# A change to a kernel

A Trainium2 kernel in raw Bass. Each change is traced through the code before it is run; then its result is given, and at the end why.

## The inputs

From the reference program:

~~~python
kernel_name = 'mk_metaformer_d1_conv_nchw2048_r4_c02cf1'
_drawn_inputs = setup_inputs
def setup_inputs(seed: int=0):
    np.random.seed(seed)
    _w = jnp.asarray
    def _rec_inputs():
        import jax
        import jax.numpy as jnp
        _gk = jax.random.key(seed)
        x = -0.0002221 + 1 * jax.random.normal(jax.random.fold_in(_gk, 1), (16, 512, 24, 8), jnp.float32)
        return x
    x = _rec_inputs()
    def _L0_conv_setup():
        import jax, jax.numpy as jnp
        from jax import lax
        import numpy as np
        B, C, H, W = (16, 512, 24, 8)
        CR = C // 8
        key = jax.random.key(seed)
        k1, k2, k3, k4 = jax.random.split(key, 4)
        x = jax.random.normal(k1, (B, C, H, W), dtype=jnp.float32)
        fc1_w = jax.random.normal(k2, (CR, C), dtype=jnp.float32) * (1.0 / np.sqrt(C))
        fc2_w = jax.random.normal(k3, (C, CR), dtype=jnp.float32) * (1.0 / np.sqrt(CR))
        sa_w = jax.random.normal(k4, (1, 2, 7, 7), dtype=jnp.float32) * 0.1
        return {'x': x, 'fc1_w': fc1_w, 'fc2_w': fc2_w, 'sa_w': sa_w}
    _L0_conv_all = _L0_conv_setup()
    _L0_conv_in = {k: v for k, v in _L0_conv_all.items() if k in ('fc1_w', 'fc2_w', 'sa_w')}
    del _L0_conv_all
    def _L0_ffn_setup():
        import jax, jax.numpy as jnp
        import numpy as np
        EPS = 1e-05
        def _bitlinear(x, w):
            rms = jax.lax.rsqrt(jnp.maximum(jnp.mean(w * w), EPS))
            w_quant = jnp.clip(jnp.round(w * rms), -1.0, 1.0) / rms
            w_quant = jax.lax.stop_gradient(w_quant - w) + w
            scale = 127.0 / jnp.maximum(jnp.max(jnp.abs(x), axis=-1, keepdims=True), EPS)
            x_quant = jnp.clip(jnp.round(x * scale), -128.0, 127.0) / scale
            x_quant = jax.lax.stop_gradient(x_quant - x) + x
            return jnp.einsum('bsd,fd->bsf', x_quant, w_quant)
        key = jax.random.key(seed)
        k1, k2, k3 = jax.random.split(key, 3)
        n_embd, d_ff = (512, 2048)
        B, S = (4, 512)
        x = jax.random.normal(k1, (B, S, n_embd), dtype=jnp.float32)
        w1 = jax.random.normal(k2, (d_ff, n_embd), dtype=jnp.float32) * 0.02
        w2 = jax.random.normal(k3, (n_embd, d_ff), dtype=jnp.float32) * 0.02
        return {'x': x, 'w1': w1, 'w2': w2}
    _L0_ffn_all = _L0_ffn_setup()
    _L0_ffn_in = {k: v for k, v in _L0_ffn_all.items() if k in ('w1', 'w2')}
    del _L0_ffn_all
    return {'x': x, 'L0_conv_fc1_w': _L0_conv_in['fc1_w'], 'L0_conv_fc2_w': _L0_conv_in['fc2_w'], 'L0_conv_sa_w': _L0_conv_in['sa_w'], 'L0_ffn_w1': _L0_ffn_in['w1'], 'L0_ffn_w2': _L0_ffn_in['w2']}
def setup_inputs(seed=0):
    import zlib
    import numpy as np
    out = dict(_drawn_inputs(seed))
    spreads = {}
    factors = {}
    for name, (base, spread) in spreads.items():
        noise = np.random.default_rng([zlib.crc32(name.encode()), seed]).standard_normal(out[name].shape)
        drawn = base * np.exp(spread * noise) if base else spread * noise
        out[name] = jnp.asarray(drawn.astype(out[name].dtype))
    for name, factor in factors.items():
        out[name] = (out[name] * factor).astype(out[name].dtype)
    return out
~~~

## The kernel

This version passes the check below. Parts that the changes do not touch are left out, as marked.

~~~python
import concourse.bass as bass
from concourse import mybir
from contextlib import ExitStack
def metaformer_kernel(nc, x, fc1_w, fc2_w, sa_w, w1, w2, out):
    f32, f16, bf16 = mybir.dt.float32, mybir.dt.float16, mybir.dt.bfloat16
    ALU, ACT, AX = mybir.AluOpType, mybir.ActivationFunctionType, mybir.AxisListType
    B, C, H, W = x.shape
    F = w1.shape[0]
    J = fc1_w.shape[0]
    KS = sa_w.shape[2]
    HALO = KS // 2
    P = 128
    IMG = H * W
    TOK = 2 * IMG
    NT = TOK // P
    NC = C // P
    NF = F // P
    FB = F // 512
    NP = B // 2
    ROWS = P // W
# ... lines 21 to 24 left out
    MAGIC = 1.5 * 2 ** 23 + 0x6600
# ... lines 26 to 28 left out
    with ctx:
# ... lines 30 to 33 left out
        def sem(name):
            return ctx.enter_context(nc.semaphore(name))
        w1_room = sb("w1_room", [P, NF * C])
        w1_raw = w1_room[:, :].rearrange("p (k c) -> p k c", c=C)
        w2_raw = sb("w2_raw", [P, NC, F])
# ... lines 39 to 47 left out
        w_rms = sb("w_rms", [P, 2])
# ... lines 49 to 95 left out
        ca_tanh = sb("ca_tanh", [P, NC, 2])
        ca = sb("ca", [P, NC, 2])
        ca_r1 = sb("ca_r1", [P, NC, 2])
        ca_split = sb("ca_split", [P, NC, 2, 3], bf16)
# ... lines 100 to 117 left out
        ps_t = [pb(f"ps_t{i}", [P, 1024], f16) for i in range(2)]
        ps_o = pb("ps_o", [P, 512])
        front = [pb(f"front{i}", [P, 512]) for i in range(2)]
        small = pb("small", [P, 512])
        front16 = [b[:, :].bitcast(f16) for b in front]
        h_start = [ps_h[0][:, :], ps_h[1][:, :], ps_h[0][:, :], ps_h[1][:, :]]
        h_loop = [ps_h[0][:, :], ps_h[1][:, :], ps_t[0][:, :].bitcast(f32), ps_t[1][:, :].bitcast(f32)]
        fc1_ps = small[0:J, 16:20]
        fc2_ps = small[:, 32:32 + 2 * NC].rearrange("p (k i) -> p k i", i=2)
        conv_ps = small[:, 48:48 + 3 * NT].rearrange("p (o j) -> p o j", j=3)
        ms_ps = ps_o[:, 4 * P - 2:4 * P]
        ROW_COLS = 3 * 2 * W
        BAND_ROWS = ROWS + 2 * HALO
        PER_BANK = 512 // ROW_COLS
        band_ps = [(0, PER_BANK, ps_h[0][:, 0:PER_BANK * ROW_COLS]),
                   (PER_BANK, PER_BANK, ps_h[1][:, 0:PER_BANK * ROW_COLS]),
                   (2 * PER_BANK, BAND_ROWS - 2 * PER_BANK,
                    small[:, 256:256 + (BAND_ROWS - 2 * PER_BANK) * ROW_COLS])]
        caT_ps = small[:, 128:128 + C // 2].bitcast(bf16)
        x_loaded = [sem(f"x_loaded{i}") for i in range(2)]
        w1_loaded = [sem(f"w1_loaded{i}") for i in range(4)]
        w2_loaded = [sem(f"w2_loaded{i}") for i in range(4)]
        fc_loaded = sem("fc_loaded")
        taps_loaded = sem("taps_loaded")
        out_stored = [sem(f"out_stored{i}") for i in range(2)]
        consts_ready = sem("consts_ready")
        masks_ready = sem("masks_ready")
# ... lines 145 to 147 left out
        fc_ready = sem("fc_ready")
# ... lines 149 to 152 left out
        band_ready = sem("band_ready")
        squares_done = sem("squares_done")
        w_sum_ready = sem("w_sum_ready")
# ... lines 156 to 163 stand in the diff
        w_unit_ready = sem("w_unit_ready")
        vector_step = sem("vector_step")
        pool_step = sem("pool_step")
# ... lines 167 to 177 left out
        fc2_done = sem("fc2_done")
# ... lines 179 to 207 left out
        class Pair:
            def __init__(self, c):
                self.c, self.par = c, c % 2
            def at(self, k, more=0):
                return k * self.c + more
            def half(self, k, more=0):
                return k * (self.c // 2) + more
            def plus(self, d):
                return Pair(self.c + d)
        class Tile:
            def __init__(self, pair, s):
                self.pair, self.s = pair.plus(s // NT), s % NT
                self.par = (self.pair.par * NT + self.s) % 2
                self.third = self.s % 3
            def at(self, k=1, more=0):
# ... lines 223 to 235 stand in the diff
        def weight_block(k, n, m):
            return (m // 2, 2 * n + m % 2) if k == 0 else (n // 2, n % 2 * 8 + m)
        def weight_dst(k, n):
# ... lines 239 to 241 left out
        def weight_src(k, n):
            return ps_t[n % 2][:, :].rearrange("p (a b) -> p a b", b=2 * P if k == 0 else P)
        def quarter(k, raw, i):
            return raw[:, 4 * i:4 * i + 4, :] if k == 0 else raw[:, i, :]
        OUT_BANK, V1_BANK, XQ_BANK, X_BANK, CA_BANK = [0, 1, 0], [1, 0, 0, 0], [1, 1, 0], [0, 1, 1], [0, 1, 1]
        def wait_all(eng, pairs):
            for semaphore, value in pairs:
                wait(eng, semaphore, value)
# ... lines 250 to 254 left out
        def _(sp):
            def load_x(pair):
                wait(sp, x_turned, pair.at(NT, -NT))
                for i in range(2):
                    sp.dma_start(x_in[pair.par][:, :, i * IMG:(i + 1) * IMG],
                                 x_v[pair.at(2, i)]).then_inc(x_loaded[pair.par], 16)
            def store_out(pair):
                for i in range(2):
                    wait(sp, out_ready, pair.at(NT, 2 + i))
# ... lines 264 to 269 stand in the diff
                last = min(KS - 1, wi + HALO)
# ... lines 271 to 282 stand in the diff
                wait(sp, o_done, tile.at(1, -1))
                for half in range(2):
                    wait(sp, g16_ready, tile.at(2, half + 1))
                    sp.dma_start_transpose(hq[tile.par][:, half * NF // 2:(half + 1) * NF // 2, :],
                                           g16[tile.par][:, half * F // 2:(half + 1) * F // 2]
                                           ).then_inc(h_turned[tile.par][half], 16)
            turn_h(Tile(Pair(0), 0))
            for c in range(NP):
                turn_h(Tile(Pair(c), 1))
                if c > 0:
                    store_out(Pair(c - 1))
                if c < NP - 3:
                    load_x(Pair(c + 3))
                turn_h(Tile(Pair(c), 2))
                if c < NP - 1:
                    turn_h(Tile(Pair(c + 1), 0))
            store_out(Pair(NP - 1))
            for par in range(2):
                sp.wait_ge(out_stored[par], 32 * NP // 2 + 32)
        @block.gpsimd
        def _(pool):
# ... lines 304 to 323 left out
                               base=-3, pattern=[[0, IMG]], channel_multiplier=1).then_inc(consts_ready, 1)
            pool.memset(band[:, :, :, :, :], 0.0).then_inc(band_zeroed, 1)
            pool.memset(band_mid[:, :, :, :, :], 0.0).then_inc(band_zeroed, 1)
# ... lines 327 to 337 stand in the diff
                def mark(self, ins):
                    self.done += 1
                    ins.then_inc(pool_step, 1)
# ... lines 341 to 344 left out
            def rstd(out_ap, tmp, var, eps, n, signal):
                chain.link(pool.tensor_scalar(tmp, var, eps, 1.0, ALU.add, ALU.mult))
                pool.tensor_tensor(out_ap, tmp, half_pow[:, 0:n], ALU.pow).then_inc(signal, 1)
            def normalise1(pair, *tiles):
                cols = slice(tiles[0], tiles[-1] + 1)
                wait(pool, stats1_ready, pair.at(NT, tiles[-1] + 1))
                chain.link(pool.tensor_scalar(ve1[:, cols], mv1[:, cols, 1], LN_EPS1, 1.0, ALU.add, ALU.mult))
                chain.mark(pool.tensor_tensor(rs1[:, cols], ve1[:, cols], half_pow[:, cols], ALU.pow))
                chain.link(pool.tensor_scalar(minus_mean[:, cols], mv1[:, cols, 0], -1.0, 0.0, ALU.mult, ALU.add))
                wait(pool, v1_turned, pair.at(NC))
                wait(pool, scaled, pair.at(NT))
                for s in tiles:
                    pool.tensor_scalar(v1[:, s, :], xt[pair.par][:, s, :], minus_mean[:, s:s + 1], rs1[:, s:s + 1],
                                       ALU.add, ALU.mult).then_inc(normed, 1)
# ... lines 359 to 362 left out
            def round_x(tile):
                wait(pool, q1_ready, tile.at(1, 1))
                c = cen[tile.par]
                pool.tensor_scalar(c[:, :], c[:, :], q1[tile.par][:, 0:1], MAGIC, ALU.mult, ALU.add).then_inc(cen_rounded, 1)
# ... lines 367 to 369 left out
                pool.tensor_scalar(s1[tile.pair.par][:, tile.s:tile.s + 1], lim1[:, :], w_unit[:, 0:1], 1.0,
                                   ALU.mult, ALU.mult).then_inc(s1_ready, 1)
            def round_g(tile):
                wait(pool, q2_ready, tile.at(1, 1))
                for half in range(2):
                    part = g[tile.par][:, half * F // 2:(half + 1) * F // 2]
                    pool.tensor_scalar(part, part, q2[tile.par][:, 0:1], MAGIC, ALU.mult, ALU.add).then_inc(g_rounded, 1)
                if tile.at() == 0:
                    pool.wait_ge(w_unit_ready, 2)
                wait(pool, res_ready, tile.at(1, -2))
                pool.tensor_scalar(s2[tile.third][:, :], lim127[:, :], w_unit[:, 1:2], 1.0,
# ... lines 381 to 394 stand in the diff
            round_g(Tile(Pair(0), 1))
            normalise1(Pair(2), 0, 1, 2)
            def body(pair, attend, normalise, turn):
                for s in range(NT):
# ... lines 399 to 401 left out
                    if turn and s == NT - 1:
                        normalise1(pair.plus(3), 0)
                    if normalise or s < NT - 2:
                        round_g(Tile(pair, s + 2))
                if turn:
                    normalise1(pair.plus(3), 1, 2)
            for c in range(NP):
                body(Pair(c), c < NP - 2, c < NP - 1, c < NP - 3)
        @block.scalar
        def _(act):
# ... lines 412 to 417 left out
            def copy_x(tile, bank):
                wait(act, x_turned, tile.at(1, 1))
                wait(act, q1_ready, tile.at(1, 1 - 2 * NT))
                copy(xt[tile.pair.par][:, tile.s, :], front[bank][:, :], xt_ready)
            def token_mean(pair, k, bank):
                wait(act, max_ready, pair.at(NC, k + 1))
                if k == 0:
                    wait(act, fc1_done, pair.at(1))
                for i in range(2):
                    wait(act, mean_ready, pair.at(2 * NC, 2 * k + i - 1))
                    copy(junk_m[:, i, :], front[bank][:, i * IMG:(i + 1) * IMG], mean_ready, scale=1.0 / IMG,
                         accum_out=pooled[:, k, 2 + i:3 + i])
            def gate_channels(pair):
                wait(act, fc2_done, pair.at(1, 1))
                wait(act, ca_ready, pair.at(1))
                copy(ca_tanh[:, :, :], fc2_ps, ca_tanh_ready, ACT.Tanh, scale=0.5)
            def copy_caT(pair):
                wait(act, ca_turned, pair.at(1, 1))
                wait(act, ca_spread, pair.at(NT))
                copy(caT[:, :], caT_ps[0:6, :], caT_ready)
            def sum_channels(tile):
                wait(act, scaled, tile.at(1, 1))
                wait(act, stat_ready, tile.pair.at(1, -1))
                wait(act, summed, tile.at())
                copy(junk_p[:, :], pv[tile.pair.par][:, tile.s, :], summed, scale=1.0 / C,
                     accum_out=ch_stat[tile.pair.par][:, tile.s, 0:1])
            def gate_tokens(pair):
                wait(act, conv_sum_ready, pair.at(1, 1))
                copy(sg_tanh[pair.par][:, :], conv_sum[:, :], sg_tanh_ready, ACT.Tanh, scale=0.5)
            def copy_xq(tile, bank):
                wait(act, xq_turned, tile.at(1, 1))
                wait(act, h_done, tile.at(FB, FB - NT * FB))
                copy(xq[tile.pair.par][:, tile.s, :, :],
                     front16[bank][:, 0:C].rearrange("p (k q) -> p k q", k=NC), xq_ready, bias=-F16_ZERO)
            def gelu(tile, gate=None, banks=h_loop, blocks=range(FB)):
                wait(act, s1_ready, tile.at(1, 1))
                for b in blocks:
                    if b == 0 and gate:
                        gate_tokens(gate)
                    wait(act, h_done, tile.at(FB, b + 1))
                    copy(g[tile.par][:, b * 512:(b + 1) * 512], banks[b], g_ready, ACT.Gelu,
                         scale=s1[tile.pair.par][:, tile.s:tile.s + 1])
            def pack_g(tile, out_tile=None, out_bank=None):
                if tile.at() < 2:
                    act.wait_ge(w_turned, 10)
                for half in range(2):
                    cols = slice(half * F // 2, (half + 1) * F // 2)
                    wait(act, g_rounded, tile.at(2, half + 1))
                    wait(act, h_turned[tile.par][half], tile.turns(-1))
# ... lines 467 to 469 left out
            def copy_out(tile, bank):
                wait(act, res_turned, tile.at(1, 1))
# ... lines 472 to 482 stand in the diff
                for n in banks:
                    act.wait_ge(w_turned, 8 * k + n + 1)
                    copy(weight_dst(k, n), weight_src(k, n), w_copied_s, ACT.Tanh, scale=16.0,
                         bias=sharp_bias[:, 0:1])
            pair0, pair1, pair2 = Pair(0), Pair(1), Pair(2)
            for s in range(NT):
                copy_x(Tile(pair0, s), s % 2)
            act.wait_ge(fc_turned, 1)
# ... lines 491 to 536 stand in the diff
                gelu(Tile(pair, 2), nxt if normalise else None)
                pack_g(Tile(pair, 1), Tile(pair.plus(-1), 2) if pair.c > 0 else None, OUT_BANK[0])
                if attend:
                    token_mean(att, 0, V1_BANK[0])
                    token_mean(att, 1, V1_BANK[1])
                if normalise:
                    copy_xq(Tile(nxt, 0), XQ_BANK[0])
                if attend:
                    token_mean(att, 2, V1_BANK[2])
                if normalise:
                    gelu(Tile(nxt, 0))
                pack_g(Tile(pair, 2), Tile(pair, 0), OUT_BANK[1])
                if attend:
                    token_mean(att, 3, V1_BANK[3])
                if normalise:
                    copy_xq(Tile(nxt, 1), XQ_BANK[1])
                if attend:
                    gate_channels(att)
                if turn:
                    copy_x(Tile(fresh, 0), X_BANK[0])
                    copy_x(Tile(fresh, 1), X_BANK[1])
                if normalise:
                    gelu(Tile(nxt, 1), blocks=(0, 1, 2))
                if attend:
                    copy_caT(att)
                if normalise:
                    gelu(Tile(nxt, 1), blocks=(3,))
                    pack_g(Tile(nxt, 0))
                if attend:
                    sum_channels(Tile(att, 0))
                copy_out(Tile(pair, 1), OUT_BANK[2])
                if attend:
                    sum_channels(Tile(att, 1))
                    sum_channels(Tile(att, 2))
                if normalise:
                    copy_xq(Tile(nxt, 2), XQ_BANK[2])
                if turn:
                    copy_x(Tile(fresh, 2), X_BANK[2])
# ... lines 575 to 578 left out
        def _(dve):
# ... lines 580 to 589 left out
                def wait(self):
                    dve.wait_ge(vector_step, self.done)
            chain = Chain()
            link = chain.link
            def stats1(pair, *tiles):
                channel_stats(pair, *tiles)
                aggregate(pair, *tiles)
            def channel_stats(pair, *tiles):
                for s in tiles:
                    wait(dve, xt_ready, pair.at(NT, s + 1))
                    chain.mark(dve.bn_stats(st1[:, s, :], xt[pair.par][:, s, :]))
# ... lines 601 to 605 left out
            def token_max(pair, k, bank):
                wait(dve, v1_turned, pair.at(NC, k + 1))
                if k == 0:
                    wait(dve, fc1_done, pair.at(1))
                dve.tensor_reduce(pooled[:, k, 0:2], front[bank][:, 0:TOK].rearrange("p (i t) -> p i t", i=2),
                                  AX.X, ALU.max).then_inc(max_ready, 1)
            def hidden(pair):
                wait(dve, fc1_done, pair.at(1, 1))
                wait(dve, fc2_done, pair.at(1))
                link(dve.tensor_scalar(hid_r[:, :], fc1_ps, 0.0, None, ALU.max))
                dve.tensor_tensor(hid[:, :], hid_r[:, 0:2], hid_r[:, 2:4], ALU.add).then_inc(hid_ready, 1)
# ... lines 617 to 625 left out
            def scale_channels(tile, bank):
                wait(dve, ca_spread, tile.at(1, 1))
                wait(dve, normed, tile.at(1, 1))
                dve.tensor_tensor_reduce(out=pv[tile.pair.par][:, tile.s, :], in0=v1[:, tile.s, :],
                                         in1=front[bank][:, :], scale=1.0, scalar=-3.0e38, op0=ALU.mult,
                                         op1=ALU.max, accum_out=ch_stat[tile.pair.par][:, tile.s, 1:2]
                                         ).then_inc(scaled, 1)
# ... lines 633 to 642 left out
            def sum_conv(pair):
                wait(dve, conv_done, pair.at(1, 1))
                wait(dve, sg_tanh_ready, pair.at(1))
                dve.tensor_reduce(conv_sum[:, :], conv_ps, AX.X, ALU.add).then_inc(conv_sum_ready, 1)
# ... lines 647 to 649 left out
            def add_attention(tile):
# ... lines 651 to 655 left out
                link(dve.scalar_tensor_tensor(t_tile, pv[par][:, s, :], sg[par][:, s:s + 1],
                                              xt[par][:, s, :], ALU.mult, ALU.add))
# ... lines 658 to 660 left out
            def centre(tile):
# ... lines 662 to 669 left out
                link(dve.tensor_scalar(lim1[:, :], amax1[:, :], r, EPS, ALU.mult, ALU.max))
                link(dve.reciprocal(rec1[:, :], lim1[:, :]))
                wait(dve, cen_rounded, tile.at(1, -1))
                dve.tensor_scalar(q1[tile.par][:, :], rec1[:, :], r, 127.0, ALU.mult, ALU.mult).then_inc(q1_ready, 1)
            def hidden_max(tile, i):
                wait(dve, g_ready, tile.at(FB, (i + 1) * FB // 2))
                if tile.at() < 2:
                    dve.wait_ge(eps_ready, 2)
                first = tile.par * GSTEP
                chain.mark(dve.tensor_reduce(amax2[:, i:i + 1],
                                             w1_room[:, first + i * F // 2:first + (i + 1) * F // 2 + i], AX.X,
                                             ALU.max, apply_absolute_value=True))
            def hidden_scale(tile):
                chain.wait()
                wait(dve, s2_ready, tile.at())
                link(dve.tensor_scalar(lim127[:, :], amax2[:, 0:1], amax2[:, 1:2], 1.0 / 127.0, ALU.max, ALU.mult))
                wait(dve, g_rounded, tile.at(2, -2))
                dve.reciprocal(q2[tile.par][:, :], lim127[:, :]).then_inc(q2_ready, 1)
            def add_ffn(tile):
                wait(dve, o_done, tile.at(1, 1))
# ... lines 690 to 713 stand in the diff
                link(dve.reciprocal(w_unit[:, k:k + 1], w_rms[:, k:k + 1]))
                dve.tensor_scalar(w_unit[:, k:k + 1], w_unit[:, k:k + 1], 1.0 / 127.0, None,
                                  ALU.mult).then_inc(w_unit_ready, 1)
            def copy_weights(k, banks):
                for n in banks:
                    dve.wait_ge(w_turned, 8 * k + n + 1)
                    dst = weight_dst(k, n)
                    dve.tensor_scalar(dst, weight_src(k, n), F16_ZERO - 1, F16_ZERO + 1, ALU.max,
                                      ALU.min).then_inc(w_clipped, 1)
                    dve.wait_ge(w_clipped, copied(k, n)[1])
                    dve.tensor_scalar(dst, dst, -F16_ZERO, None, ALU.add).then_inc(w_copied_v, 1)
# ... lines 725 to 734 left out
            def make_bands():
# ... lines 736 to 743 left out
                for lo, hi, parts in ((0, H - ROWS, slice(0, SPLIT)), (H - ROWS, ROWS, slice(SPLIT, P))):
                    dve.tensor_copy(mid_v[parts, :, lo:hi, :],
                                    band_v[parts, :, ROWS + lo:ROWS + hi, :]).then_inc(band_ready, 1)
            dve.memset(inv_n[:, :], 1.0 / (F * C)).then_inc(masks_ready, 1)
# ... lines 748 to 804 stand in the diff
                nxt, att, fresh = pair.plus(1), pair.plus(2), pair.plus(3)
                if pair.c > 0:
                    add_ffn(Tile(pair.plus(-1), 2))
                if normalise:
                    token_gate(nxt)
                    add_attention(Tile(nxt, 0))
                    centre(Tile(nxt, 0))
                if attend:
                    token_max(att, 0, V1_BANK[0])
                hidden_max(Tile(pair, 2), 0)
                if attend:
                    token_max(att, 1, V1_BANK[1])
                hidden_max(Tile(pair, 2), 1)
                hidden_scale(Tile(pair, 2))
                if attend:
                    token_max(att, 2, V1_BANK[2])
                add_ffn(Tile(pair, 0))
                if normalise:
                    add_attention(Tile(nxt, 1))
                    centre(Tile(nxt, 1))
                if attend:
                    token_max(att, 3, V1_BANK[3])
                if normalise:
                    hidden_max(Tile(nxt, 0), 0)
                    hidden_max(Tile(nxt, 0), 1)
                if attend:
                    hidden(att)
                if normalise:
                    hidden_scale(Tile(nxt, 0))
                add_ffn(Tile(pair, 1))
                if normalise:
                    add_attention(Tile(nxt, 2))
                if attend:
                    split_gate(att)
                if normalise:
                    centre(Tile(nxt, 2))
                    hidden_max(Tile(nxt, 1), 0)
                if attend:
                    scale_channels(Tile(att, 0), CA_BANK[0])
# ... lines 844 to 866 left out
        def _(pe):
            def turn_x(tile, bank, freed):
                wait(pe, x_loaded[tile.pair.par], tile.pair.half(32, 32))
                wait_all(pe, freed)
                for k in range(NC):
                    last = pe.transpose(front[bank][:, tile_cols(k)], x_in[tile.pair.par][:, k, tile_cols(tile.s)],
                                        id32[:, :])
                last.then_inc(x_turned, 1)
                return [(xt_ready, tile.at(1, 1))]
            def turn_v1(pair, k, bank, freed):
                wait(pe, normed, pair.at(NT, NT))
                wait_all(pe, freed)
                for s in range(NT):
                    last = pe.transpose(front[bank][:, tile_cols(s)], v1[:, s, tile_cols(k)], id32[:, :])
                last.then_inc(v1_turned, 1)
                return [(mean_ready, pair.at(2 * NC, 2 * k + 2))]
            def fc1(pair):
                wait(pe, max_ready, pair.at(NC, NC))
                wait(pe, mean_ready, pair.at(2 * NC, 2 * NC))
# ... lines 886 to 906 left out
            def conv(pair):
# ... lines 908 to 917 left out
            def turn_xq(tile, bank, freed):
                wait(pe, cen_rounded, tile.at(1, 1))
                wait_all(pe, freed)
                q = low_halves(cen[tile.par][:, :])
                for k in range(NC):
                    last = pe.transpose(front16[bank][:, tile_cols(k)], q[:, tile_cols(k)], id16[:, :])
                last.then_inc(xq_turned, 1)
                return [(xq_ready, tile.at(1, 1))]
            def ffn_in(tile, banks=h_loop, blocks=range(FB)):
                wait(pe, xq_ready, tile.at(1, 1))
                if banks is h_start:
# ... lines 929 to 931 left out
                for b in blocks:
                    wait(pe, g_ready, tile.at(FB, before[b]))
                    for k in range(NC):
                        last = pe.matmul(banks[b], xq[tile.pair.par][:, tile.s, k, :],
                                         w1T[:, k, b * 512:(b + 1) * 512], start=(k == 0), stop=(k == NC - 1))
                    last.then_inc(h_done, 1)
            def ffn_out(tile, quarters):
                for i in quarters:
                    wait(pe, h_turned[tile.par][i // 2], tile.turns())
# ... lines 941 to 947 left out
            def turn_res(tile, bank, freed):
                wait(pe, res_ready, tile.at(1, 1))
                wait_all(pe, freed)
                for k in range(NC):
# ... lines 952 to 954 left out
            def weight_mean(k):
                pe.wait_ge(w_sum_ready, k + 1)
                pe.wait_ge(masks_ready, 1)
                pe.wait_ge(fc_ready, 2)
                wait(pe, w_ms_ready, k)
                pe.matmul(ms_ps[:, k:k + 1], inv_n[:, :], w_sum[:, k:k + 1], start=True, stop=True).then_inc(ms_ready, 1)
# ... lines 961 to 967 stand in the diff
                        c, f = weight_block(k, n, m)
                        src = raw[:, f, tile_cols(c)] if k == 0 else raw[:, c, tile_cols(f)]
                        last = pe.transpose(ps_t[n % 2][:, tile_cols(m)], low_halves(src), id16[:, :])
                    last.then_inc(w_turned, 1)
            def turn_fc():
                pe.wait_ge(fc_loaded, 32)
                for k in range(NC):
# ... lines 975 to 977 left out
                for k in range(NC):
                    last = pe.transpose(front[1][0:J, tile_cols(k)], fc2_raw[:, k, :], id32[:, :])
                last.then_inc(fc_turned, 1)
                return [(fc_ready, 2)]
            def place_bands():
                pe.wait_ge(taps_ready, 1)
                for row, n, dst in band_ps:
                    for i in range(n):
                        start = DIAG0 - W * (row + i - 2 * HALO)
                        last = pe.matmul(dst[:, i * ROW_COLS:(i + 1) * ROW_COLS], diagonal[:, start:start + P],
                                         taps_split[:, :, :, :].rearrange("k j c w -> k (j c w)"), start=True, stop=True)
                last.then_inc(band_placed, 1)
            def weights_ready(k):
                pe.wait_ge(*copied(k, BY_VECTOR[k][-1]))
                pe.wait_ge(*copied(k, BY_SCALAR[k][-1]))
            pair0, pair1, pair2 = Pair(0), Pair(1), Pair(2)
            pe.wait_ge(consts_ready, 6)
            a = turn_x(Tile(pair0, 0), 0, [])
# ... lines 996 to 1051 stand in the diff
                nxt, att, fresh = pair.plus(1), pair.plus(2), pair.plus(3)
                a = [(xq_ready, pair.at(NT, NT))]
                b = [(xt_ready, att.at(NT, NT))] if attend else [(scaled, NP * NT), (out_ready, pair.at(NT, -2))]
                if attend:
                    a = a + b
                ffn_in(Tile(pair, 2))
                if pair.c > 0:
                    a = turn_res(Tile(pair.plus(-1), 2), OUT_BANK[0], a)
                if attend:
                    b = turn_v1(att, 0, V1_BANK[0], b)
                ffn_out(Tile(pair, 0), (0, 1))
                if attend:
                    a = turn_v1(att, 1, V1_BANK[1], a)
                ffn_out(Tile(pair, 0), (2,))
                if normalise:
                    b = turn_xq(Tile(nxt, 0), XQ_BANK[0], b)
                ffn_out(Tile(pair, 0), (3,))
                if attend:
                    a = turn_v1(att, 2, V1_BANK[2], a)
                if normalise:
                    ffn_in(Tile(nxt, 0))
                b = turn_res(Tile(pair, 0), OUT_BANK[1], b)
                if attend:
                    a = turn_v1(att, 3, V1_BANK[3], a)
                ffn_out(Tile(pair, 1), (0, 1))
                ffn_out(Tile(pair, 1), (2,))
                if normalise:
                    b = turn_xq(Tile(nxt, 1), XQ_BANK[1], b)
# ... lines 1080 to 1082 left out
                if attend:
                    if turn:
                        a = turn_x(Tile(fresh, 0), X_BANK[0], a)
                    fc2(att)
                    if turn:
                        b = turn_x(Tile(fresh, 1), X_BANK[1], b)
                if normalise:
                    ffn_in(Tile(nxt, 1), blocks=(0, 1, 2))
# ... lines 1091 to 1129 left out
~~~

## The check

Each version is built for the chip and then run in the instruction-level simulator with its race detector on. The run must end, and the outputs must be finite and agree with the reference within bounds. A version can fail by a data race, a semaphore race, a deadlock, NaN or inf, wrong values, a read of memory that it has not written, or a refusal by the build. The simulator fills memory that was never written with NaN and refuses most reads of bytes that still belong to an earlier tile.

## Change 1, to the kernel above

~~~diff
--- before.py
+++ after.py
@@ -156,8 +156,7 @@
         ms_ready = sem("ms_ready")
         w_ms_ready = sem("w_ms_ready")
         w_rms_ready = sem("w_rms_ready")
-        w_even_rounded = sem("w_even_rounded")
-        w_odd_rounded = sem("w_odd_rounded")
+        w_rounded = sem("w_rounded")
         w_turned = sem("w_turned")
         w_copied_s = sem("w_copied_s")
         w_copied_v = sem("w_copied_v")
@@ -223,13 +222,13 @@
                 return self.pair.at(NT * k, self.s * k + more)
             def turns(self, more=0):
                 return 16 * (self.at() // 2 + 1 + more)
-        SQUARES_BY_VECTOR = [(2,), (2, 3)]
-        BY_VECTOR = [(1, 3), (1, 5)]
+        SQUARES_BY_SCALAR = (2, 3)
+        BY_VECTOR = [(1, 3, 5), (1, 5)]
         BY_SCALAR = [[n for n in range(8) if n not in BY_VECTOR[k]] for k in range(2)]
         def copied(k, n):
             for semaphore, banks in ((w_copied_v, BY_VECTOR), (w_copied_s, BY_SCALAR)):
                 if n in banks[k]:
-                    return semaphore, k * len(banks[0]) + banks[k].index(n) + 1
+                    return semaphore, sum(len(banks[j]) for j in range(k)) + banks[k].index(n) + 1
         def wait(eng, semaphore, value):
             if value > 0:
                 eng.wait_ge(semaphore, value)
@@ -264,6 +263,10 @@
                     sp.dma_start(out_v[pair.at(2, i)], out_sb[pair.par][:, :, i * IMG:(i + 1) * IMG]).then_inc(out_stored[pair.par], 16)
             for par in range(2):
                 sp.sem_inc(out_stored[par], 32)
+            w1_v = w1.rearrange("(k p) c -> p k c", p=P)
+            w2_v = w2.rearrange("(k p) f -> p k f", p=P)
+            for i in range(4):
+                sp.dma_start(w1_raw[:, 4 * i:4 * i + 4, :], w1_v[:, 4 * i:4 * i + 4, :]).then_inc(w1_loaded[i], 16)
             sp.wait_ge(taps_zeroed, 1)
             for wi in range(W):
                 first = max(0, wi + HALO - (W - 1))
@@ -271,12 +274,9 @@
                 slot = (W - 1) - (wi + HALO - first)
                 sp.dma_start(taps_rev[wi:TAPS:W, :, slot:slot + last - first + 1],
                              sa_w[0, :, :, first:last + 1].rearrange("c d k -> d c k")).then_inc(taps_loaded, 16)
-            w1_v = w1.rearrange("(k p) c -> p k c", p=P)
-            w2_v = w2.rearrange("(k p) f -> p k f", p=P)
             for i in range(4):
-                sp.dma_start(w1_raw[:, 4 * i:4 * i + 4, :], w1_v[:, 4 * i:4 * i + 4, :]).then_inc(w1_loaded[i], 16)
-            load_x(Pair(1))
-            for i in range(4):
+                if i == 2:
+                    load_x(Pair(1))
                 sp.dma_start(w2_raw[:, i, :], w2_v[:, i, :]).then_inc(w2_loaded[i], 16)
             load_x(Pair(2))
             def turn_h(tile):
@@ -327,11 +327,11 @@
             def weight_rms(k):
                 pool.wait_ge(w_ms_ready, k + 1)
                 pool.tensor_tensor(w_rms[:, k:k + 1], w_ms[:, k:k + 1], half_pow[:, 0:1], ALU.pow).then_inc(w_rms_ready, 1)
-            def round_weights(k, raw):
+            def round_weights(k, raw, quarters):
                 pool.wait_ge(w_rms_ready, k + 1)
-                for i in (1, 3):
+                for i in quarters:
                     part = quarter(k, raw, i)
-                    pool.tensor_scalar(part, part, w_rms[:, k:k + 1], MAGIC, ALU.mult, ALU.add).then_inc(w_odd_rounded, 1)
+                    pool.tensor_scalar(part, part, w_rms[:, k:k + 1], MAGIC, ALU.mult, ALU.add).then_inc(w_rounded, 1)
             class Chain:
                 def __init__(self, done):
                     self.done = done
@@ -381,14 +381,16 @@
                                    ALU.mult, ALU.mult).then_inc(s2_ready, 1)
             normalise1(Pair(0), 0, 1, 2)
             weight_rms(0)
-            round_weights(0, w1_raw)
-            normalise1(Pair(1), 0, 1, 2)
+            round_weights(0, w1_raw, (0, 1, 2, 3))
             rstd2(Tile(Pair(0), 0))
             round_x(Tile(Pair(0), 0))
             weight_rms(1)
-            round_weights(1, w2_raw)
+            round_weights(1, w2_raw, (0,))
             rstd2(Tile(Pair(0), 1))
             round_x(Tile(Pair(0), 1))
+            round_weights(1, w2_raw, (1,))
+            normalise1(Pair(1), 0, 1, 2)
+            round_weights(1, w2_raw, (2, 3))
             round_g(Tile(Pair(0), 0))
             rstd2(Tile(Pair(0), 2))
             round_x(Tile(Pair(0), 2))
@@ -472,11 +474,10 @@
                 wait(act, out_stored[tile.pair.par], tile.pair.half(32, 32))
                 copy(out_sb[tile.pair.par][:, :, tile_cols(tile.s)],
                      front[bank][:, :].rearrange("p (k q) -> p k q", k=NC), out_ready)
-            def squares(k, raw, loaded, turns):
-                for turn in turns:
-                    i = [i for i in range(4) if i not in SQUARES_BY_VECTOR[k]][turn]
+            def squares(k, raw, loaded, i):
+                for turn in (SQUARES_BY_SCALAR.index(i),):
                     act.wait_ge(loaded[i], 16)
-                    wait(act, squares_done, 3 * k + turn)
+                    wait(act, squares_done, 2 * k + turn)
                     dst = junk[:, :].rearrange("p (a b) -> p a b", b=C) if k == 0 else junk[:, :]
                     copy(dst, quarter(k, raw, i), squares_done, ACT.Square, accum_out=w_sq[:, k, i:i + 1])
             def copy_weights(k, banks):
@@ -491,46 +492,47 @@
             copy(fc1T[:, :, :], ps_o[:, 0:NC * J].rearrange("p (k j) -> p k j", k=NC), fc_ready)
             act.wait_ge(fc_turned, 2)
             copy(fc2T[:, :], front[1][0:J, :], fc_ready)
+            squares(0, w1_raw, w1_loaded, 2)
             for k in range(NC):
                 token_mean(pair0, k, k % 2)
-            squares(0, w1_raw, w1_loaded, (0, 1))
+            squares(0, w1_raw, w1_loaded, 3)
             gate_channels(pair0)
-            squares(0, w1_raw, w1_loaded, (2,))
             copy_caT(pair0)
+            squares(1, w2_raw, w2_loaded, 2)
             for s in range(NT):
                 sum_channels(Tile(pair0, s))
+            act.wait_ge(masks_ready, 2)
+            copy_weights(0, (0,))
+            copy_x(Tile(pair1, 0), 1)
+            copy_x(Tile(pair1, 1), 0)
+            copy_weights(0, (2,))
+            gate_tokens(pair0)
+            copy_x(Tile(pair1, 2), 1)
+            squares(1, w2_raw, w2_loaded, 3)
+            copy_weights(0, (4,))
+            copy_xq(Tile(pair0, 0), 0)
+            copy_weights(0, (6, 7))
+            gelu(Tile(pair0, 0), None, h_start)
+            copy_weights(1, (0,))
+            copy_xq(Tile(pair0, 1), 0)
+            gelu(Tile(pair0, 1), None, h_start, (0, 1))
+            copy_weights(1, (2,))
+            gelu(Tile(pair0, 1), None, h_start, (2, 3))
+            token_mean(pair1, 0, 1)
+            copy_weights(1, (3,))
+            token_mean(pair1, 1, 0)
+            copy_weights(1, (4,))
+            token_mean(pair1, 2, 1)
+            copy_xq(Tile(pair0, 2), 0)
+            token_mean(pair1, 3, 1)
+            copy_weights(1, (6, 7))
+            pack_g(Tile(pair0, 0))
+            gate_channels(pair1)
+            copy_x(Tile(pair2, 0), 0)
+            copy_x(Tile(pair2, 1), 1)
+            copy_caT(pair1)
             for s in range(NT):
-                copy_x(Tile(pair1, s), (s + 1) % 2)
-            act.wait_ge(masks_ready, 2)
-            copy_weights(0, (0, 2))
-            gate_tokens(pair0)
-            copy_weights(0, (4, 5, 6, 7))
-            squares(1, w2_raw, w2_loaded, (0,))
-            copy_xq(Tile(pair0, 0), 0)
-            token_mean(pair1, 0, 1)
-            squares(1, w2_raw, w2_loaded, (1,))
-            gelu(Tile(pair0, 0), None, h_start, (0, 1))
-            token_mean(pair1, 1, 1)
-            token_mean(pair1, 2, 0)
-            gelu(Tile(pair0, 0), None, h_start, (2, 3))
-            copy_weights(1, (0,))
-            token_mean(pair1, 3, 1)
-            copy_weights(1, (2, 3))
-            gate_channels(pair1)
-            copy_weights(1, (4,))
-            copy_xq(Tile(pair0, 1), 0)
-            copy_caT(pair1)
-            copy_weights(1, (6, 7))
-            sum_channels(Tile(pair1, 0))
-            gelu(Tile(pair0, 1), None, h_start, (0,))
-            sum_channels(Tile(pair1, 1))
-            gelu(Tile(pair0, 1), None, h_start, (1,))
-            sum_channels(Tile(pair1, 2))
-            gelu(Tile(pair0, 1), None, h_start, (2, 3))
-            pack_g(Tile(pair0, 0))
-            copy_x(Tile(pair2, 0), 1)
-            copy_xq(Tile(pair0, 2), 0)
-            copy_x(Tile(pair2, 1), 1)
+                sum_channels(Tile(pair1, s))
             copy_x(Tile(pair2, 2), 0)
             def body(pair, attend, normalise, turn):
                 nxt, att, fresh = pair.plus(1), pair.plus(2), pair.plus(3)
@@ -690,24 +692,21 @@
                 wait(dve, s2_ready, tile.at(1, 1))
                 dve.scalar_tensor_tensor(res[tile.par][:, :], ps_o[:, :], s2[tile.third][:, 0:1],
                                          t[tile.pair.par][:, tile.s, :], ALU.mult, ALU.add).then_inc(res_ready, 1)
-            def squares(k, raw, loaded):
-                for i in SQUARES_BY_VECTOR[k]:
+            def squares(k, raw, loaded, quarters):
+                for i in quarters:
                     dve.wait_ge(loaded[i], 16)
                     part = quarter(k, raw, i)
                     dst = junk_v[:, :].rearrange("p (a b) -> p a b", b=C) if k == 0 else junk_v[:, :]
                     link(dve.tensor_tensor_reduce(out=dst, in0=part, in1=part, scale=1.0, scalar=0.0, op0=ALU.mult,
                                                   op1=ALU.add, accum_out=w_sq[:, k, i:i + 1]))
             def weight_sum(k):
-                dve.wait_ge(squares_done, 3 + 2 * k)
+                dve.wait_ge(squares_done, 2 + 2 * k)
                 dve.tensor_reduce(w_sum[:, k:k + 1], w_sq[:, k, :], AX.X, ALU.add).then_inc(w_sum_ready, 1)
             def weight_floor(k):
                 dve.wait_ge(ms_ready, k + 1)
                 dve.tensor_scalar(w_ms[:, k:k + 1], ms_ps[:, k:k + 1], EPS, None, ALU.max).then_inc(w_ms_ready, 1)
-            def round_weights(k, raw):
+            def weight_unit(k):
                 dve.wait_ge(w_rms_ready, k + 1)
-                for i in (0, 2):
-                    part = quarter(k, raw, i)
-                    dve.tensor_scalar(part, part, w_rms[:, k:k + 1], MAGIC, ALU.mult, ALU.add).then_inc(w_even_rounded, 1)
                 if k == 1:
                     dve.reciprocal(w_unit[:, k:k + 1], w_rms[:, k:k + 1]).then_inc(w_unit_ready, 1)
                     return
@@ -748,57 +747,60 @@
             dve.memset(sharp_bias[:, :], -16.0 * F16_ZERO).then_inc(masks_ready, 1)
             pair0, pair1, pair2 = Pair(0), Pair(1), Pair(2)
             stats1(pair0, 0, 1, 2)
+            squares(0, w1_raw, w1_loaded, (0, 1))
+            token_max(pair0, 0, 0)
+            token_max(pair0, 1, 1)
             make_taps()
+            token_max(pair0, 2, 0)
+            token_max(pair0, 3, 1)
+            hidden(pair0)
+            weight_sum(0)
             make_bands()
-            for k in range(NC):
-                token_max(pair0, k, k % 2)
-            hidden(pair0)
-            squares(0, w1_raw, w1_loaded)
+            weight_floor(0)
             split_gate(pair0)
-            weight_sum(0)
-            scale_channels(Tile(pair0, 0), 0)
-            weight_floor(0)
-            scale_channels(Tile(pair0, 1), 1)
-            scale_channels(Tile(pair0, 2), 0)
-            round_weights(0, w1_raw)
+            squares(1, w2_raw, w2_loaded, (0,))
+            for s in range(NT):
+                scale_channels(Tile(pair0, s), s % 2)
+            weight_unit(0)
+            copy_weights(0, (1,))
             split_stats(pair0)
-            copy_weights(0, (1,))
-            stats1(pair1, 0, 1, 2)
+            squares(1, w2_raw, w2_loaded, (1,))
             sum_conv(pair0)
             copy_weights(0, (3,))
             token_gate(pair0)
             add_attention(Tile(pair0, 0))
+            weight_sum(1)
             centre(Tile(pair0, 0))
-            token_max(pair1, 0, 1)
-            squares(1, w2_raw, w2_loaded)
-            weight_sum(1)
-            token_max(pair1, 1, 1)
             weight_floor(1)
-            token_max(pair1, 2, 0)
-            round_weights(1, w2_raw)
+            copy_weights(0, (5,))
             add_attention(Tile(pair0, 1))
+            centre(Tile(pair0, 1))
+            weight_unit(1)
+            stats1(pair1, 0, 1, 2)
             dve.wait_ge(w_turned, 8)
             for i in range(2):
                 dve.memset(g_eps[i], EPS).then_inc(eps_ready, 1)
+            hidden_max(Tile(pair0, 0), 0)
+            copy_weights(1, (1,))
+            hidden_max(Tile(pair0, 0), 1)
+            hidden_scale(Tile(pair0, 0))
+            add_attention(Tile(pair0, 2))
+            token_max(pair1, 0, 1)
+            centre(Tile(pair0, 2))
+            token_max(pair1, 1, 0)
+            hidden_max(Tile(pair0, 1), 0)
+            token_max(pair1, 2, 1)
+            hidden_max(Tile(pair0, 1), 1)
+            hidden_scale(Tile(pair0, 1))
+            copy_weights(1, (5,))
             token_max(pair1, 3, 1)
-            copy_weights(1, (1,))
             hidden(pair1)
-            centre(Tile(pair0, 1))
             split_gate(pair1)
-            hidden_max(Tile(pair0, 0), 0)
-            copy_weights(1, (5,))
-            scale_channels(Tile(pair1, 0), 1)
-            hidden_max(Tile(pair0, 0), 1)
-            scale_channels(Tile(pair1, 1), 0)
-            hidden_scale(Tile(pair0, 0))
-            scale_channels(Tile(pair1, 2), 1)
-            add_attention(Tile(pair0, 2))
-            centre(Tile(pair0, 2))
-            hidden_max(Tile(pair0, 1), 0)
-            hidden_max(Tile(pair0, 1), 1)
+            channel_stats(pair2, 0, 1)
+            for s in range(NT):
+                scale_channels(Tile(pair1, s), (1, 0, 1)[s])
             split_stats(pair1)
-            hidden_scale(Tile(pair0, 1))
-            channel_stats(pair2, 0, 1, 2)
+            channel_stats(pair2, 2)
             sum_conv(pair1)
             aggregate(pair2, 0, 1, 2)
             def body(pair, attend, normalise, turn):
@@ -961,7 +963,7 @@
             def turn_weights(k, raw, banks):
                 for n in banks:
                     i = n // 2
-                    pe.wait_ge(w_odd_rounded if i % 2 else w_even_rounded, 2 * k + i // 2 + 1)
+                    pe.wait_ge(w_rounded, 4 * k + i + 1)
                     if n >= 2 or k:
                         pe.wait_ge(*copied(k, n - 2) if n >= 2 else copied(k - 1, n + 6))
                     for m in range(8):
@@ -996,56 +998,55 @@
             b = turn_x(Tile(pair0, 1), 1, [])
             a = turn_x(Tile(pair0, 2), 0, a)
             b = turn_fc()
-            place_bands()
-            b = turn_v1(pair0, 0, 0, a)
-            a, b = b, [(fc_ready, 2)]
+            a = turn_v1(pair0, 0, 0, a)
             b = turn_v1(pair0, 1, 1, b)
             a = turn_v1(pair0, 2, 0, a)
             b = turn_v1(pair0, 3, 1, b)
+            place_bands()
             fc1(pair0)
             fc2(pair0)
+            weight_mean(0)
             turn_ca(pair0)
             a = spread_ca(Tile(pair0, 0), 0, a)
             b = spread_ca(Tile(pair0, 1), 1, b)
-            weight_mean(0)
+            turn_weights(0, w1_raw, (0,))
             a = spread_ca(Tile(pair0, 2), 0, a)
+            turn_weights(0, w1_raw, (1,))
             b = turn_x(Tile(pair1, 0), 1, b)
             a = turn_x(Tile(pair1, 1), 0, a)
-            b = turn_x(Tile(pair1, 2), 1, b)
-            turn_weights(0, w1_raw, (0, 1))
             pe.wait_ge(band_ready, 2)
             conv(pair0)
-            turn_weights(0, w1_raw, (2, 3, 4, 5, 6, 7))
+            turn_weights(0, w1_raw, (2, 3))
+            b = turn_x(Tile(pair1, 2), 1, b)
+            turn_weights(0, w1_raw, (4, 5))
+            weight_mean(1)
+            a = turn_xq(Tile(pair0, 0), 0, a)
+            turn_weights(0, w1_raw, (6, 7))
             weights_ready(0)
+            ffn_in(Tile(pair0, 0), h_start)
+            turn_weights(1, w2_raw, (0, 1))
+            a = turn_xq(Tile(pair0, 1), 0, a)
+            ffn_in(Tile(pair0, 1), h_start, (0, 1))
+            turn_weights(1, w2_raw, (2,))
+            ffn_in(Tile(pair0, 1), h_start, (2, 3))
             b = turn_v1(pair1, 0, 1, b)
-            a = turn_xq(Tile(pair0, 0), 0, a)
-            ffn_in(Tile(pair0, 0), h_start, (0,))
-            b = turn_v1(pair1, 1, 1, b)
-            a = turn_v1(pair1, 2, 0, a)
-            weight_mean(1)
-            ffn_in(Tile(pair0, 0), h_start, (1,))
-            ffn_in(Tile(pair0, 0), h_start, (2,))
+            turn_weights(1, w2_raw, (3,))
+            a = turn_v1(pair1, 1, 0, a)
+            turn_weights(1, w2_raw, (4,))
+            b = turn_v1(pair1, 2, 1, b)
+            turn_weights(1, w2_raw, (5,))
+            a = turn_xq(Tile(pair0, 2), 0, a)
             b = turn_v1(pair1, 3, 1, b)
-            ffn_in(Tile(pair0, 0), h_start, (3,))
-            turn_weights(1, w2_raw, (0, 1, 2))
+            turn_weights(1, w2_raw, (6, 7))
             fc1(pair1)
-            turn_weights(1, w2_raw, (3,))
+            a = turn_x(Tile(pair2, 0), 0, a)
             fc2(pair1)
-            turn_weights(1, w2_raw, (4,))
-            a = turn_xq(Tile(pair0, 1), 0, a)
-            turn_weights(1, w2_raw, (5,))
+            b = turn_x(Tile(pair2, 1), 1, b)
             turn_ca(pair1)
-            turn_weights(1, w2_raw, (6,))
+            weights_ready(1)
             b = spread_ca(Tile(pair1, 0), 1, b)
             a = spread_ca(Tile(pair1, 1), 0, a)
-            turn_weights(1, w2_raw, (7,))
-            ffn_in(Tile(pair0, 1), h_start, (0,))
             b = spread_ca(Tile(pair1, 2), 1, b)
-            ffn_in(Tile(pair0, 1), h_start, (1, 2, 3))
-            weights_ready(1)
-            b = turn_x(Tile(pair2, 0), 1, b)
-            a = turn_xq(Tile(pair0, 2), 0, a)
-            b = turn_x(Tile(pair2, 1), 1, b)
             a = turn_x(Tile(pair2, 2), 0, a)
             conv(pair1)
             def body(pair, attend, normalise, turn):
~~~

### Trace

**Step 1. The diff in order.**
- Two rounding semaphores become `w_rounded`.
- `SQUARES_BY_SCALAR = (2, 3)`, `BY_VECTOR = [(1, 3, 5), (1, 5)]`, and `copied` sums the lengths of earlier entries.
- SP: w1 loads go before the taps; `load_x(Pair(1))` goes between w2 quarters 1 and 2.
- Pool: rounds all four quarters of each weight, with `normalise1(Pair(1))` later.
- ACT: one quarter per `squares` call, new start order.
- DVE: `squares` takes quarters, `weight_sum` waits `2 + 2 * k`, `weight_unit` rounds nothing. In the new start order `make_bands` follows `hidden(pair0)` and `weight_sum(0)`.
- PE: `turn_weights` waits `w_rounded`. `place_bands` moves behind the four `turn_v1`, and the rest is reordered over `front`, `ps_h`, `ps_t`, `small` and `ps_o`.

**Step 2. Copy counts.** Vector values: (0,1)=1, (0,3)=2, (0,5)=3, (1,1)=4, (1,5)=5. DVE issues them in that order, so the `w_clipped` wait takes the same values. Scalar values: k=0 banks 0,2,4,6,7 give 1..5; k=1 banks 0,2,3,4,6,7 give 6..11. ACT issues exactly that order. The counts agree.

**Step 3. `w_rounded`.** Only Pool increments it: 0..3 for k=0, then 0, 1, 2, 3 for k=1. `4 * k + i + 1` gives 1..8. Bank n=5 of k=1 has i=2 and waits 7, its own quarter.

**Step 4. Squares.** ACT calls are (0,2), (0,3), (1,2), (1,3), waiting for 0, 1, 2, 3 on `squares_done`. `weight_sum` waits 2 and 4. DVE writes columns 0 and 1 of `w_sq` for both weights before each sum. Rounding in place waits on `w_rms_ready`, which descends from that sum, so no square reads rounded bytes.

**Step 5. SP.** `load_x(Pair(1))` waits for 0, `load_x(Pair(2))` for `x_turned` 3, which PE supplies in its first three turns. The w1 loads wait on nothing. No cycle begins here.

**Step 6. Front banks, pair 1.** PE `turn_v1` banks are 1,0,1,1; DVE `token_max` 1,0,1,1; ACT `token_mean` 1,0,1,1. Spreads use 1,0,1 and `scale_channels` `(1, 0, 1)[s]`. Pair 2's `turn_x` uses 0,1,0 and `copy_x` 0,1,0. Pair 0's `xq` tiles all use bank 0 on both sides. At pair 0, `turn_v1(pair0, 1, 1, b)` takes `fc_ready` 2, as bank 1 needs.

**Step 7. Deadlock, first weight.** PE `turn_weights(0, (0,))` waits `w_rounded` 1. That needs `weight_floor(0)`, which DVE issues before `split_gate(pair0)`, and `weight_mean(0)`, which PE issues before `turn_ca`. Bank 2 needs copied(0,0), issued by ACT after `sum_channels` 2, hence after `scaled` 3; PE's third spread comes earlier. Bank 3 needs DVE's copy of bank 1, before `split_stats`. Bank 5 needs copy 3, after `sum_conv`, and PE's conv is already issued. `weight_mean(1)` needs ACT's square (1,3), which only follows `copy_x` of pair 1's last tile, turned before it. No cycle.

**Step 8. Deadlock, second weight.** Banks 0 and 1 need copied(0,6) and (0,7), which ACT issues before `gelu(Tile(pair0, 0))`. Bank 2 needs ACT's bank 0 copy, which stands right after that gelu. Pool's `normalise1(Pair(1))` needs `stats1_ready` 6, given by DVE right after `weight_unit(1)`. Bank 7 needs DVE's copy of bank 5, which waits `w_turned` 14; PE makes 14 before `turn_xq(Tile(pair0, 2))`. Pool's `round_g(Tile(pair0, 0))` waits `q2_ready` 1, and DVE's `hidden_scale` precedes `centre(Tile(pair0, 2))`, which needs the later `rstd2`. The order runs through.

**Step 9. Overlays.** gelu writes g in `w1_room` only after `ffn_in`, which PE issues after all eight k=0 turns. `g_eps` waits `w_turned` 8. `pack_g` waits 10. `xt[0]` is overwritten by pair 2 only after `q1_ready` 1..3. Where `junk` lies is left out.

**Step 10. `ps_o`.** `weight_mean(1)` writes column 511 while DVE may have read column 510; `wait(pe, w_ms_ready, k)` asks for 1, after that read.

**Step 11. The bank `small`.** ROW_COLS = 48, BAND_ROWS = 22, PER_BANK = 10, so two band rows lie in `small[:, 256:352]`. The same 2 KiB bank holds `fc1_ps` (16:20), `fc2_ps` (32:40), `conv_ps` and `caT_ps` (columns 128:384). Before the change DVE ran `make_bands` ahead of every `token_max(pair0)`, and `fc1` waits `max_ready` 4, so the band read was finished before PE touched `small` again. Is that still so?

PE now runs `place_bands`, `fc1`, `fc2`, `weight_mean(0)`, `turn_ca`. DVE runs four `token_max`, `hidden(pair0)`, `weight_sum(0)`, `make_bands`. `fc1` stays safe: `hidden` waits `fc1_done` 1 before `make_bands` starts. `turn_ca` overlaps the band bytes in 256:352, but `split_gate(pair0)` follows `make_bands` on DVE, so its operand orders it.

`fc2(pair0)` is different. It can start on `hid_ready` 1, which `hidden` gives before `make_bands`. DVE then waits for `squares_done` 2 and the band placement, both of which can come without `fc2`. No printed wait puts the PE write of `small[:, 32:40]` before or after the DVE read of `small[:, 256:352]`. The bytes are disjoint, but the Trainium skill's PSUM page says that engines collide by bank and quadrant, not by address, and both accesses span all 128 partitions.

**Step 12. The third engine.** ACT's `gate_channels(pair0)` reads `fc2_ps` right after square (0,3), the event that releases DVE's `weight_sum(0)`. That ACT read and the DVE band read of `small` are unordered too; `split_gate` comes too late to separate them. The same PSUM page counts reads against reads of two engines.

**Step 13. Could a hidden line close it?** The rest of `fc1`, `fc2` and the front of `make_bands` are left out. The only printed PE wait on the bands is `pe.wait_ge(band_ready, 2)`, after `turn_ca`. By likely durations `fc2` ends during the roughly 2 µs square, and the `ps_h` parts may be read first, so actual overlap in time is doubtful; nothing printed orders the accesses.

**Step 14. Weighing.** Counts, bank alternation, overlays and wait cycles close. The remaining fault is the unordered use of `small` by `fc2`, `gate_channels` and `make_bands`. A check of ordering per PSUM bank would report it first; a check of bytes or of simulated overlap alone would let it through. The forecast is a bank conflict, with real uncertainty.

Verdict before the run: it fails with a data race (chance of passing: 48 in 100).

### Result

The version failed with a data race.

~~~text
PsumBankConflict: PSUM bank conflict (core 0): DVE READ(small) and the earlier PE WRITE(small) both use PSUM bank 7, partitions 0-31, and nothing orders them: the earlier instruction is PE instruction #62 and engine DVE is only synchronized with PE instructions through #58.
Prior Instruction I-3157 :  PE Matmult out=[dt.float32@small_set+38:[[512, 128], [1, 2]]] in=[dt.float32@hid_set:[[2, 64], [1, 2]], dt.float32@fc2T_set+384:[[512, 64], [1, 128]]] start_tensor_calc=True stop_tensor_calc=True tile_size=(64, 128) tile_position=(0, 0)  update:S[fc2_done]++1
Current Instruction I-1731 : DVE TensorCopy wait:S[vector_step]>=11 out=[dt.bfloat16@band_set+264:[[2304, 128], [384, 6], [1, 16]]] in=[dt.float32@small_set+256:[[512, 128], [8, 6], [48, 2], [1, 8]]]  update:S[vector_step]++1
~~~

## Trying a fix

Steps 11 and 12 found this fault. PE instruction #62, `fc2`, writes `small_set+38`; the DVE copy of `small_set+256` into `band_set` knows PE only through #58. A repair can finish the band reads before `fc2(pair0)`, which also puts ACT's `gate_channels(pair0)` behind them.

~~~diff
--- before.py
+++ after.py
@@ -1005,4 +1005,5 @@
             place_bands()
             fc1(pair0)
+            pe.wait_ge(band_ready, 2)
             fc2(pair0)
             weight_mean(0)
@@ -1015,5 +1016,4 @@
             b = turn_x(Tile(pair1, 0), 1, b)
             a = turn_x(Tile(pair1, 1), 0, a)
-            pe.wait_ge(band_ready, 2)
             conv(pair0)
             turn_weights(0, w1_raw, (2, 3))
~~~

`band_ready` 2 follows the band copies, so `fc2` and, through `fc2_done`, ACT's read come after them; `conv(pair0)` stays behind the same wait. No cycle appears: `make_bands` needs `fc1`, square (0,3) and `place_bands`, none of which needs `fc2`. The count rests on `band_ready` covering the reads of `small`, which is likely since `conv` relied on it. A second fault in the reordered start, such as over `junk`, remains possible. Chance of passing: 77 in 100.

The patched version passed the check.

The run confirms that waiting for `band_ready` 2 before `fc2(pair0)` orders the accesses, on the simulator; the patched version was not run on a chip. It cures the fault. That `band_ready` covers the `small` reads was inferred before the run, since the lines that make those reads are left out; the passing check bears it out. It gives up the overlap of `fc2` with `make_bands`. `make_bands` placed before `token_max(pair0, 3, 1)` would likely also do, through `max_ready` 4. The removed second wait was redundant.

## Why change 1 failed

The deciding rule is the Trainium skill's PSUM page: engines collide by bank and quadrant, so disjoint bytes do not protect the pair.

In the passing kernel `make_bands` stood before every `token_max(pair0)`. `fc1` waits for `max_ready` 4, so the band read had ended before PE wrote `small` again.

A chip is exposed too: overlap in time raises `PSUM_COLLISION` and can corrupt the read. How often it would overlap is not run.

The trace in hindsight. The forecast was right, and step 11 decided it. Step 11 leaned on left-out lines for the start of `fc2` on `hid_ready` and for the ordering of `turn_ca` by the operand of `split_gate`. The message supports the first: the PE matmul reads `hid_set`, which `hidden` writes just as it gives `hid_ready`. It does not speak to the second. Step 13's doubt is settled for the checker, which asks for ordering; real overlap in time stays open. Step 12's second pair is not named in the message; in the patched version ACT's read waits for `fc2_done`, so it too comes after the bands.

To carry over. When a block that reads or writes PSUM moves on its engine, list every access by another engine to the same bank and 32-partition quadrant and find, for each, what still orders the two, even where the bytes are disjoint.
